# A change to a kernel

A Trainium2 kernel in raw Bass. Each change is traced through the code before it is run; then its result is given, and at the end why.

## The inputs

From the reference program:

~~~python
kernel_name = 'mk_adj_preln_d4_adj_r2_82f669'
~~~

The reference program's inputs, by name, type and shape:

~~~text
x: float32 [8, 1024, 128]
adj: int32 [8, 1024, 1024]
L0_gnn_W: float32 [256, 128]
L0_gnn_b: float32 [128]
L1_gnn_W: float32 [128, 128]
L1_gnn_a: float32 [256, 1]
L2_gnn_W: float32 [128, 128]
L2_gnn_b: float32 [128]
L2_gnn_a: float32 [4, 64]
L3_gnn_W: float32 [128, 128]
L3_gnn_a: float32 [256, 1]
~~~

## The kernel

This version passes the check below. Parts that the changes do not touch are left out, as marked.

~~~python
from contextlib import ExitStack
import concourse.bass as bass
from concourse import mybir
P = 128
F32 = mybir.dt.float32
BF16 = mybir.dt.bfloat16
I32 = mybir.dt.int32
U32 = mybir.dt.uint32
ALU = mybir.AluOpType
ACT = mybir.ActivationFunctionType
AX = mybir.AxisListType
S = 25
EPS = 1e-5
SLOPE = 0.2
RSQRT_SEED = 0x5F3759DF
STEEP = 2.0 ** 100
class Chain:
    def __init__(self, eng, sem):
        self.eng, self.sem, self.n = eng, sem, 0
    def __call__(self, ins):
        self.n += 1
        return ins.then_inc(self.sem, 1)
    def settle(self, n=None):
        self.eng.wait_ge(self.sem, self.n if n is None else n)
    def restart(self):
        self.settle()
        self.eng.sem_clear(self.sem)
        self.n = 0
def graph_layers(nc, x, adj, w0, b0, w1, a1, w2, b2, a2, w3, a3, out):
    B, N, C = x.shape
    T = N // P
    HEADS = [0, 1, a2.shape[0], 1]
    HM = max(HEADS)
    G0 = [0, 0, 1, 1 + HM]
    NG = sum(HEADS)
    GROUPS = [0, 1, 2, 1]
    A0 = [0, 0, T, 3 * T]
    NA = 4 * T
    QUAD = 4
    Q = N // QUAD
    KV = 8 * ((S + 7) // 8)
    SLOTS = 3
    ROWS = N + 1
    CH = 2
    TC = T // CH
    assert C == P and N % P == 0 and T == 8 and HM == 4 and B % 2 == 0
    H0_TURNS = (3, 5)
    def width(layer):
        return C // HEADS[layer] + 1
    def second_group(layer, i):
        if layer != 2 or not -1 <= i < T - 1:
            return []
        return [(HM // 2 + q // T, q % T) for q in range(2 * i + 3 if i >= 0 else 0, min(2 * i + 5, 2 * T))]
    ALONE = T // 2
    def shared(k, t):
        return k != G0[2] or t < ALONE
    def rough_count(k, t):
        return k * T - (k > G0[2]) * (T - ALONE) + t + 1
    NR = rough_count(NG - 1, T - 1)
    LISTS = {
        (1, -1): (3, 2), (1, 0): (4, 3), (1, 3): (5, 4), (2, -1): (6, 5), (2, 8): (7, 6), (3, -1): (None, 7),
        (3, 2): (8, None), (3, 4): (9, 8), (3, 6): (10, 9),
    }
    MAXIMA = {(1, -1): 0, (1, 5): 1, (2, 0): 2, (2, 12): 3, (3, -1): 4, (3, 0): 5, (3, 3): 6, (3, 7): 7}
    TURNS = {(1, -1): 4, (1, 1): 5, (1, 5): 6, (1, 7): 7, (3, 1): 8, (3, 3): 9, (3, 5): 10, (3, 7): 11}
    CODES = {(1, -1): 3, (1, 0): 4, (1, 3): 5, (2, -1): 6, (2, 8): 7, (3, 2): 8, (3, 4): 9, (3, 6): 10}
    HALF_NORMS = ((1, 6), (2, 12))
    EARLY = 3
    def ahead(b, t, more2):
        return [(b + 1 + t // T, t % T)] if t < T or more2 else []
    table = nc.dram_tensor("h0_table", (B * ROWS, C), F32).ap()
    table_v = table.rearrange("(b r) c -> b r c", r=ROWS)
    x_v = x.rearrange("b (t p) c -> b p t c", p=P)
    out_v = out.rearrange("b (t p) c -> b p t c", p=P)
    adj_v = adj.rearrange("b (t p) n -> b t p n", p=P)
    with ExitStack() as ctx:
        def sb(name, shape, dt=F32):
            return ctx.enter_context(nc.sbuf_tensor(name, shape, dt))
        def ps(name, shape, dt=F32):
            return ctx.enter_context(nc.psum_tensor(name, shape, dt))
        def sem(name):
            return ctx.enter_context(nc.semaphore(name))
        ident = sb("ident", [P, P])
        ident_bf = sb("ident_bf", [P, P], BF16)
        ones = sb("ones", [P, P])
# ... lines 86 to 91 left out
        b0_row = sb("b0_row", [1, C])
        wr = [None] + [sb(f"wr{l}", [P, C + 3 * HEADS[l]]) for l in (1, 2, 3)]
        wa1 = [None] + [sb(f"wa1_{l}", [P, HEADS[l], P]) for l in (1, 2, 3)]
        b2_all = sb("b2_all", [P, C + 3 * HM])
        b2_col = sb("b2_col", [P, 1])
# ... lines 97 to 107 left out
        near = sb("near", [P, KV * QUAD])
        index = sb("index", [P, T, KV], U32)
        idle = sb("idle", [1, 2])
        gathered = sb("gathered", [P, SLOTS, S * C])
        agg = sb("agg", [P, T, C])
        x_next = sb("x_next", [P, T, C])
# ... lines 114 to 116 left out
        stats = sb("stats", [P, T, 6])
        meanvar_one = sb("meanvar_one", [P, T, 2])
        meanvar = sb("meanvar", [P, B, T, 2])
# ... lines 120 to 147 left out
        room = edges[:, :, :, :].bitcast(F32).rearrange("p h t n -> p (h t n)")
        x_all = room[:, 0:B * T * C].rearrange("p (b t c) -> p b t c", b=B, t=T)
        h_all = room[:, B * T * C:2 * B * T * C].rearrange("p (b t c) -> p b t c", b=B, t=T)
        b2_row = aggT[0:1, 2 * P:2 * P + C + 3 * HM]
        w_turned = (hT[:, C:2 * C], hT[:, 2 * C:3 * C])
        ps_mask = ps("ps_mask", [P, T, P], BF16)
        ps_x = ps("ps_x", [P, 2, 512])
        ps_s = ps("ps_s", [P, 2, 512])
        ps_acc = ps("ps_acc", [P, 2, 512])
        ps_small = ps("ps_small", [P, 512])
        ps_code = ps_small[:, 512 - Q:512]
        ps_w = [ps_acc[:, 0, :], ps_acc[:, 1, :]]
        ps_wa = [ps_s[:, 0, :], ps_acc[:, 0, :], ps_acc[:, 1, :]]
        def s1_row(g):
            return (ps_s, ps_x)[g % 2][:, :, :]
        weights_in = sem("weights_in")
        consts_ready = sem("consts_ready")
        diag_ready = sem("diag_ready")
        wprep_ps = sem("wprep_ps")
        wprep_sb = sem("wprep_sb")
        weights_ready = sem("weights_ready")
        all_loaded = [sem("all_loaded0"), sem("all_loaded1")]
        x_loaded = sem("x_loaded")
        h0_loaded = sem("h0_loaded")
        table_stored = sem("table_stored")
        rows_stored = [sem("rows_stored0"), sem("rows_stored1")]
        adj_loaded = sem("adj_loaded")
        gather_done = [sem(f"gather_done{k}") for k in range(SLOTS)]
        chain_done = sem("chain_done")
        adj_cast = sem("adj_cast")
        mask_ps = sem("mask_ps")
        mask_next_ready = sem("mask_next_ready")
        mask_ready = sem("mask_ready")
        codes_ps = sem("codes_ps")
        codes_used = sem("codes_used")
        index_ready = sem("index_ready")
        idle_done = sem("idle_done")
        gather_free = sem("gather_free")
        norm_ready = sem("norm_ready")
        h_ready = sem("h_ready")
        turned_ps = sem("turned_ps")
        turned_sb = sem("turned_sb")
        sage_ps = sem("sage_ps")
        sage_used = sem("sage_used")
        wh_ps = sem("wh_ps")
        wh_sb = sem("wh_sb")
# ... lines 194 to 217 left out
        def _(sp):
            def load(dst, src):
                sp.dma_start(dst, src, allow_slow_non_contiguous=True).then_inc(weights_in, 16)
            def load_adj(b, t):
                if not (isinstance(b, int) and b * T + t == 0):
                    sp.wait_ge(adj_cast, b * T + t)
                sp.dma_start(adj_in[:, :], adj_v[b, t]).then_inc(adj_loaded, 16)
            def table_rows(b):
                return table_v[b, 0:N, :].rearrange("(t p) c -> p t c", p=P)
            def store_half(b, half):
                ts = slice(half * T // 2, (half + 1) * T // 2)
                sp.wait_ge(x_done, 2 * b + half + 1)
                sp.dma_start(out_v[b][:, ts, :], xc[:, ts, :]).then_inc(rows_stored[half], 16)
            def turn(b, more, more2):
                if more:
                    for t in range(EARLY + 3, T + EARLY + 3):
                        if t == T + EARLY - 1:
                            sp.wait_ge(turned_ps, 10 * (b + 1))
                            sp.dma_start(h[:, :, :], table_rows(b + 1)).then_inc(h0_loaded, 16)
                        for at in ahead(b, t, more2):
                            load_adj(*at)
                        if t == T + EARLY + 1:
                            store_half(b, 0)
                        if t == EARLY + 3:
                            sp.wait_ge(sage_used, 2 * b + 2)
                            sp.dma_start(x_next[:, :, :], x_v[b + 1]).then_inc(x_loaded, 16)
                else:
                    store_half(b, 0)
                store_half(b, 1)
            for g in range(2):
                for b in range(g * B // 2, (g + 1) * B // 2):
                    sp.dma_start(x_all[:, b], x_v[b]).then_inc(all_loaded[g], 16)
                if g == 0:
                    load_adj(0, 0)
            sp.wait_ge(consts_ready, 3)
            for half in range(2):
                bs = slice(half * B // 2, (half + 1) * B // 2)
                sp.dma_start(table_v[bs, N, :], aggT[bs, N - C:N]).then_inc(rows_stored[half], 16)
            for t in range(1, 4):
                load_adj(0, t)
            for b in range(B):
                sp.wait_ge(h_ready, T * (b + 1))
                sp.dma_start(table_rows(b), h_all[:, b]).then_inc(table_stored, 16)
            load(w0_sb[:, :, :], w0.rearrange("(s k) o -> k s o", k=P))
            load(b0_row[:, :], b0.rearrange("(a n) -> a n", a=1))
            load(b2_row[:, 0:C], b2.rearrange("(a n) -> a n", a=1))
            load(b2_col[:, :], b2.rearrange("(n a) -> n a", a=1))
            load(wr[1][:, 0:C], w1)
            load(wr[3][:, 0:C], w3)
            load(hT[:, 0:C], w2)
            for l, a in ((1, a1), (3, a3)):
                for s in range(2):
                    load(aggT[:, 2 * l + s:2 * l + s + 1], a[s * C:(s + 1) * C, :])
            D = C // HM
            for s in range(2):
                for g in range(HM):
                    load(aggT[g * D:(g + 1) * D, 16 + s * HM + g:17 + s * HM + g],
                         a2[g, s * D:(s + 1) * D].rearrange("(d a) -> d a", a=1))
            sp.dma_start(x_next[:, :, :], x_v[0]).then_inc(x_loaded, 16)
            sp.wait_ge(table_stored, 16 * B)
            sp.dma_start(h[:, :, :], table_rows(0)).then_inc(h0_loaded, 16)
            for t in range(4, T):
                load_adj(0, t)
            for t in range(EARLY + 3):
                load_adj(1, t)
            with sp.Fori(0, B - 2) as b:
                turn(b, True, True)
            turn(B - 2, True, False)
            turn(B - 1, False, False)
            for half in range(2):
                sp.wait_ge(rows_stored[half], 16 + 16 * B)
        @block.gpsimd
        def _(pool):
            nc.gpsimd.iota(code_base[:, :], pattern=[[-16, Q]], base=16 * Q, channel_multiplier=0,
                           allow_small_or_imprecise_dtypes=True).then_inc(diag_ready, 1)
            nc.gpsimd.memset(idle[:, :], 0.0).then_inc(diag_ready, 1)
            pool.wait_ge(diag_ready, 2)
            pool.wait_ge(consts_ready, 2)
            for m in (ident_bf, ident):
                nc.gpsimd.affine_select(out=m[:, :], in_=m[:, :], compare_op=ALU.not_equal, fill=1.0, base=0,
                                        pattern=[[-1, P]], channel_multiplier=1).then_inc(diag_ready, 1)
            nc.gpsimd.memset(quad_bits[:, :], 0.0).then_inc(diag_ready, 1)
            for k in range(QUAD):
                pool.wait_ge(diag_ready, 5 + k)
                nc.gpsimd.affine_select(out=quad_bits[:, :], in_=quad_bits[:, :], compare_op=ALU.not_equal,
                                        fill=float(8 >> k), base=-k, pattern=[[-QUAD, P // QUAD]],
                                        channel_multiplier=1).then_inc(diag_ready, 1)
            for half in range(2):
                pool.wait_ge(rows_stored[half], 16)
            pool.wait_ge(table_stored, 16 * B)
            with pool.Fori(0, B) as b:
                for t in range(T):
                    pool.wait_ge(index_ready, b * T + t + 1)
                    nc.gpsimd.tensor_tensor(idle[:, 1:2], idle[:, 0:1], idle[:, 0:1], ALU.add)\
                      .then_inc(idle_done, 1)
                    pool.wait_ge(gather_free, 1)
                    pool.wait_ge(gather_free, b * T + t + (t < 2))
                    pool.wait_ge(idle_done, b * T + t + 1)
                    for k in range(S):
                        nc.gpsimd.indirect_dma_start(
                            out=gathered[:, t % SLOTS, k * C:(k + 1) * C], out_offset=None, in_=table,
                            in_offset=bass.IndirectOffsetOnAxis(ap=index[:, t, k:k + 1], axis=0),
                        ).then_inc(gather_done[t % SLOTS], 16)
        @block.vector
        def _(dve):
            step = Chain(dve, chain_done)
            def row_stats(src, t):
                step(nc.vector.bn_stats(out=stats[:, t, :], in_=src[:, t, :]))
            def invert(bs, ts=slice(0, T)):
                v, r, q = var[:, bs, ts], rstd[:, bs, ts], root[:, bs, ts]
                step(nc.vector.tensor_scalar(v, meanvar[:, bs, ts, 1], EPS, None, ALU.add))
                step.settle()
                step(nc.vector.tensor_scalar(q.bitcast(I32), v.bitcast(I32), 1, None, ALU.logical_shift_right))
                step.settle()
                step(nc.vector.tensor_scalar(r.bitcast(I32), q.bitcast(I32), -1.0, float(RSQRT_SEED),
                                             ALU.mult, ALU.add))
                step.settle()
                for _ in range(3):
                    step(nc.vector.tensor_tensor(q, r, r, ALU.mult))
                    step.settle()
                    step(nc.vector.scalar_tensor_tensor(out=q, in0=q, scalar=-0.5, in1=v,
                                                        op0=ALU.mult, op1=ALU.mult))
                    step.settle()
                    step(nc.vector.scalar_tensor_tensor(out=r, in0=q, scalar=1.5, in1=r,
                                                        op0=ALU.add, op1=ALU.mult))
                    step.settle()
                nc.vector.scalar_tensor_tensor(out=shift[:, bs, ts], in0=meanvar[:, bs, ts, 0], scalar=-1.0, in1=r,
                                               op0=ALU.mult, op1=ALU.mult).then_inc(norm_ready, 1)
            def norm(tiles):
                step.settle()
                for t in tiles:
                    step(nc.vector.bn_aggr(out=meanvar[:, 0, t, :], in_=stats[:, t, :]))
                step.settle()
                invert(slice(0, 1), slice(tiles[0], tiles[-1] + 1))
            def largest(*pairs):
                done = [step.n for _ in pairs]
                for r in range(KV // 8):
                    for i, (src, dst) in enumerate(pairs):
                        step.settle(done[i])
                        step(nc.vector.max(out=dst[:, 8 * r:8 * r + 8], in_=src[:, :]))
                        done[i] = step.n
                    if r < KV // 8 - 1:
# ... lines 360 to 365 left out
            def list_parts(quads_of, neighbours_of):
                pairs = []
                step.settle()
                if neighbours_of:
                    b, t = neighbours_of
                    dve.wait_ge(codes_used, b * T + t + 1)
                    step(nc.vector.tensor_scalar(quad_up[:, :], top_int[:, :], 4, None, ALU.logical_shift_right))
                    up_done = step.n
                    step(nc.vector.tensor_tensor(
                        bits[:, :, :], top_int[:, :].unsqueeze(2).to_broadcast([P, KV, QUAD]),
                        bit_of[:, :].unsqueeze(1).to_broadcast([P, KV, QUAD]), ALU.bitwise_and))
                    near_v = near[:, :].rearrange("p (k q) -> p k q", q=QUAD)
                    step.settle(up_done)
                    step(nc.vector.scalar_tensor_tensor(
                        out=near_v, in0=quad_up[:, :].unsqueeze(2).to_broadcast([P, KV, QUAD]), scalar=float(QUAD),
                        in1=place[:, :].unsqueeze(1).to_broadcast([P, KV, QUAD]), op0=ALU.mult, op1=ALU.subtract))
                    near_done = step.n
                if quads_of:
                    b, t = quads_of
                    dve.wait_ge(codes_ps, b * T + t + 1)
                    step(nc.vector.scalar_tensor_tensor(out=codes[:, :], in0=ps_code, scalar=0.0,
                                                        in1=code_base[:, :], op0=ALU.is_gt, op1=ALU.mult))
                    pairs.append((codes, top))
                if neighbours_of:
                    step.settle(near_done)
                    step(nc.vector.scalar_tensor_tensor(out=near_v, in0=bits[:, :, :], scalar=0.0, in1=near_v,
                                                        op0=ALU.is_gt, op1=ALU.mult))
                    pairs.append((near, top_near))
                if quads_of:
                    step.settle(step.n - (1 if neighbours_of else 0))
                    step(nc.vector.tensor_tensor(codes[:, :], codes[:, :], ps_code, ALU.add))
                largest(*pairs)
                if quads_of:
                    nc.vector.tensor_copy(top_int[:, :], top[:, :]).then_inc(codes_used, 1)
                if neighbours_of:
                    t = neighbours_of[1]
                    nc.vector.tensor_scalar(index[:, t, :], top_near[:, :], -1.0, first_row[:, 0:1],
                                            ALU.mult, ALU.add).then_inc(index_ready, 1)
            def next_rows():
                step.settle()
                step(nc.vector.tensor_scalar(first_row[:, :], first_row[:, :], float(ROWS), None, ALU.add))
                step.settle()
            def take_maximum(b, t):
                of_slot = len(range(t % SLOTS, T, SLOTS))
                dve.wait_ge(gather_done[t % SLOTS], b * (16 * S * of_slot) + 16 * S * (t // SLOTS + 1))
                nc.vector.tensor_reduce(agg[:, t, :], gathered[:, t % SLOTS, :].rearrange("p (k c) -> p c k", k=S),
                                        AX.X, ALU.max).then_inc(gather_free, 1)
            def beside(b, layer, i, more2):
                if (layer, i) in MAXIMA:
                    take_maximum(b + 1, MAXIMA[layer, i])
                if (layer, i) in LISTS:
                    quads_of, neighbours_of = ([] if t is None else ahead(b, t, more2) for t in LISTS[layer, i])
                    if LISTS[layer, i][1] == T and neighbours_of:
                        next_rows()
                    if quads_of or neighbours_of:
                        list_parts(*(at[0] if at else None for at in (quads_of, neighbours_of)))
            def attention(b, layer, more, more2):
                H, D1 = HEADS[layer], width(layer)
                D = D1 - 1
                HT = T * H
# ... lines 426 to 429 left out
                def small(tile):
                    return tile[:, 0:HT].rearrange("p (t h) -> p t h", h=H)
                def mark_edges(g, tiles):
                    k = G0[layer] + g
                    for t in tiles:
                        dve.wait_ge(rough_ready, b * NR + rough_count(k, t if shared(k, t) else ALONE - 1))
                        if shared(k, t):
                            ins = nc.vector.tensor_tensor(edges[:, g, t, :], edges[:, g, t, :], mask[:, t, :], ALU.min)
                        else:
                            ins = nc.vector.scalar_tensor_tensor(
                                out=edges[:, g, t, :], in0=s1_row(k).rearrange("p a n -> p (a n)"),
                                scalar=minus_s2[:, t, g:g + 1], in1=mask[:, t, :],
                                op0=ALU.is_gt, op1=ALU.mult)
                        ins.then_inc(edges_ready, 1)
                dve.wait_ge(wh_sb, b * 24 + 8 * layer)
                if layer == 2:
                    step(nc.vector.tensor_tensor(wh[:, :, :], wh[:, :, :],
                                                 b2_all[:, :].unsqueeze(1).to_broadcast([P, T, C + 3 * H]), ALU.add))
                    step.settle()
                nc.vector.tensor_reduce(top_s2[:, 0:H], s2.rearrange("p t h -> p h t"), AX.X, ALU.max)\
                  .then_inc(top_ready, 1)
                nc.vector.tensor_scalar(small(s2_steep), minus_s2, -STEEP, None, ALU.mult).then_inc(steep_ready, 1)
                dve.wait_ge(top_turned, m + 1)
                step(nc.vector.tensor_reduce(top_row[0:H, :], ps_small[0:H, 0:P], AX.X, ALU.max))
                step.settle()
                nc.vector.tensor_scalar(top_diag[0:H, 0:H], ident[0:H, 0:H], top_row[0:H, 0:1], None, ALU.mult)\
                  .then_inc(top_diag_ready, 1)
                dve.wait_ge(top_spread, m + 1)
                step(nc.vector.tensor_copy(top_all[:, 0:H], ps_small[:, 0:H]))
                step.settle()
# ... lines 460 to 462 left out
                step.settle()
                nc.vector.tensor_scalar(t_neg[:, 0:HT], t_all[:, 0:HT], 0.0, None, ALU.min).then_inc(exp_in_ready, 1)
                nc.vector.tensor_scalar(t_pos[:, 0:HT], t_all[:, 0:HT], 0.0, None, ALU.max).then_inc(exp_in_ready, 1)
                dve.wait_ge(exp_ready, 2 * m + 1)
                step(nc.vector.tensor_scalar(f2n[:, 0:HT], f2[:, 0:HT], -1.0, None, ALU.mult))
                step.settle()
                cv = cols[:, 0:HT * 2 * D1].rearrange("p (t h s d) -> p t h s d", h=H, s=2, d=D1)
                whv = wh[:, :, 0:C].rearrange("p t (h d) -> p t h d", d=D)
                W = TC * H * 2 * D1
# ... lines 472 to 485 left out
                for c in range(CH):
                    dve.wait_ge(hi_ready, b * (3 * CH) + CH * (layer - 1) + c + 1)
                    nc.vector.tensor_tensor(cols[:, c * W:(c + 1) * W], cols[:, c * W:(c + 1) * W],
                                            part[:, 0, c * W:(c + 1) * W], ALU.subtract).then_inc(rest_ready, 1)
                if layer == 2:
                    mark_edges(0, range(0, 1))
                for c in range(CH):
                    dve.wait_ge(mid_ready, b * (3 * CH) + CH * (layer - 1) + c + 1)
                    dve.wait_ge(rest_ready, b * (3 * CH) + CH * (layer - 1) + c + 1)
                    step(nc.vector.tensor_tensor(part[:, 2, c * W:(c + 1) * W], cols[:, c * W:(c + 1) * W],
                                                 part[:, 1, c * W:(c + 1) * W], ALU.subtract))
                    step.settle()
                    nc.vector.tensor_scalar(
                        npart[:, :, c * W // 2:(c + 1) * W // 2].rearrange("p k (q d) -> p k q d", d=D1),
                        part[:, :, c * W:(c + 1) * W].rearrange("p k (q s d) -> p k q s d", s=2, d=D1)[:, :, :, 1, :],
                        -1.0, None, ALU.mult).then_inc(nparts_ready, 1)
                mark_edges(0, range(int(layer == 2), T))
                HG = H // GROUPS[layer]
                for g in range(1, HG):
                    mark_edges(g, range(T))
                for i in range(GROUPS[layer] * T):
# ... lines 507 to 515 left out
                    n = b * NA + A0[layer] + i
                    dve.wait_ge(acc_used, n + 1)
                    step.settle()
                    if layer == 3 and i == T // 2 + 1:
                        dve.wait_ge(x_done, 2 * b + 1)
                    pair = halves[:, i % 4 - 1:i % 4 + 1, :, 0:HG * D1]
                    nc.vector.tensor_tensor(numer[:, :, 0:HG * D1], pair[:, :, 0, :], pair[:, :, 1, :], ALU.add)\
                      .then_inc(pairs_used, 1)
                    dve.wait_ge(pairs_used, b * (NA // 2) + (A0[layer] + i + 1) // 2)
                    nv = numer[:, :, 0:HG * D1].rearrange("p k (h d) -> p k h d", d=D1)
                    step(nc.vector.reciprocal(rden[:, :, 0:HG], nv[:, :, :, D]))
# ... lines 527 to 538 left out
                    else:
                        for k in range(2):
                            for g in range(HG):
                                xs = xc[:, t - 1 + k, (g0 + g) * D:(g0 + g + 1) * D]
                                ins = nc.vector.scalar_tensor_tensor(
                                    out=xs, in0=numer[:, k, g * D1:g * D1 + D], scalar=rden[:, k, g:g + 1], in1=xs,
                                    op0=ALU.mult, op1=ALU.add)
                                if layer == 3 and k and i % (T // 2) == T // 2 - 1:
                                    ins.then_inc(x_done, 1)
# ... lines 548 to 555 left out
            def add_elu(b, pair):
                dve.wait_ge(elu_ready, b * (T // 2) + pair + 1)
                step.settle()
                xs = xc[:, 2 * pair:2 * pair + 2, :]
                step(nc.vector.scalar_tensor_tensor(out=xs, in0=y_neg[:, :, :], scalar=-1.0, in1=xs,
                                                    op0=ALU.add, op1=ALU.add))
                step.settle()
                for k in range(2):
                    row_stats(xc, 2 * pair + k)
            def turn(b, more, more2):
                dve.wait_ge(x_loaded, b * 16 + 16)
                for half in range(2):
                    tiles = range(half * 4, half * 4 + 4)
                    ts = slice(half * 4, half * 4 + 4)
                    dve.wait_ge(sage_ps, 2 * b + half + 1)
                    dve.wait_ge(rows_stored[half], b * 16 + 16)
                    nc.vector.scalar_tensor_tensor(
                        out=xc[:, ts, :], in0=ps_s[:, half, :].rearrange("p (t c) -> p t c", c=C), scalar=0.0,
                        in1=x_next[:, ts, :], op0=ALU.max, op1=ALU.add).then_inc(sage_used, 1)
                    dve.wait_ge(sage_used, 2 * b + half + 1)
                    for t in tiles:
                        row_stats(xc, t)
                    norm(tiles)
                for layer in (1, 2, 3):
                    if layer > 1:
                        norm(range(T // 2, T))
                    if more:
                        beside(b, layer, -1, more2)
                    attention(b, layer, more, more2)
            nc.vector.memset(ident[:, :], 0.0).then_inc(consts_ready, 1)
            nc.vector.memset(ident_bf[:, :], 0.0).then_inc(consts_ready, 1)
            nc.vector.memset(aggT[:, 16:N], 0.0).then_inc(consts_ready, 1)
            nc.vector.memset(first_row[:, :], float(N)).then_inc(gather_free, 2)
            step(nc.vector.memset(ones[:, :], 1.0))
            for k in range(QUAD):
                step(nc.vector.memset(bit_of[:, k:k + 1], 8 >> k))
                step(nc.vector.memset(place[:, k:k + 1], float(k)))
            step.restart()
            for g in range(2):
                dve.wait_ge(all_loaded[g], 16 * (B // 2))
                with dve.Fori(g * B // 2, (g + 1) * B // 2) as b:
                    for t in range(T):
                        step(nc.vector.bn_stats(out=stats[:, t, :], in_=x_all[:, b, t, :]))
                    step.settle()
                    for t in range(T):
                        step(nc.vector.bn_aggr(out=meanvar_one[:, t, :], in_=stats[:, t, :]))
                    step.settle()
                    step(nc.vector.tensor_copy(meanvar[:, b, :, :], meanvar_one[:, :, :]))
                    step.restart()
                invert(slice(g * B // 2, (g + 1) * B // 2))
                step.restart()
            dve.wait_ge(diag_ready, 1)
            dve.wait_ge(gather_free, 2)
            list_parts((0, 0), None)
            list_parts((0, 1), (0, 0))
            for n, l in enumerate((1, 3, 2)):
                H = HEADS[l]
                if l == 2:
                    dve.wait_ge(wprep_ps, 5)
                    step(nc.vector.tensor_copy(wr[2][:, 0:C], ps_x[:, 0, 0:C]))
                    step(nc.vector.tensor_copy(b2_row[:, C:C + 2 * H], ps_wa[2][0:1, 64:64 + 2 * H]))
                    step.settle()
                    nc.vector.scalar_tensor_tensor(
                        out=b2_row[:, C + 2 * H:C + 3 * H], in0=b2_row[:, C:C + H], scalar=-1.0,
                        in1=b2_row[:, C + H:C + 2 * H], op0=ALU.mult, op1=ALU.subtract).then_inc(wprep_sb, 1)
                    dve.wait_ge(wprep_ps, 6)
                    step(nc.vector.tensor_copy(b2_all[:, :], ps_x[:, 1, 0:C + 3 * H]))
                else:
                    dve.wait_ge(wprep_ps, 2 * n + 1)
                    nc.vector.tensor_copy(w_turned[n], ps_x[:, n, 0:C]).then_inc(wprep_sb, 1)
                    dve.wait_ge(wprep_ps, 2 * n + 2)
                step(nc.vector.tensor_copy(wr[l][:, C:C + 2 * H], ps_wa[n][:, 0:2 * H]))
                step(nc.vector.tensor_scalar(wr[l][:, C + 2 * H:C + 3 * H], ps_wa[n][:, H:2 * H],
                                             -1.0, None, ALU.mult))
                step.settle()
                for g in range(H):
                    nc.vector.tensor_scalar(wa1[l][:, g, :], ones[:, :], wr[l][:, C + g:C + g + 1], None,
                                            ALU.mult).then_inc(weights_ready, 1)
            for t in range(2, 4):
# ... lines 635 to 644 left out
            take_maximum(0, T - 1)
            step.restart()
            with dve.Fori(0, B - 2) as b:
                turn(b, True, True)
                step.restart()
            turn(B - 2, True, False)
            turn(B - 1, False, False)
        @block.scalar
        def _(act):
            def norm(src, dst, k, tiles):
                for t in tiles:
                    nc.scalar.activation(dst[:, t, :], src[:, t, :], ACT.Relu, bias=shift[:, k, t:t + 1],
                                         scale=rstd[:, k, t:t + 1]).then_inc(h_ready, 1)
            def cast_mask(b, t):
                n = b * T + t
                act.wait_ge(adj_loaded, b * (16 * T) + 16 * (t + 1))
                if not (isinstance(b, int) and n == 0):
                    act.wait_ge(mask_ps, n)
                nc.scalar.activation(adj_bf[:, :], adj_in[:, :], ACT.Copy).then_inc(adj_cast, 1)
            def keep_mask(b, t):
                act.wait_ge(mask_ps, b * T + t + 1)
                if not (isinstance(b, int) and b == 0):
                    act.wait_ge(mask_ready, (b - 1) * T + t + 1)
                nc.scalar.activation(mask_next[:, :, t * P:(t + 1) * P], ps_mask[:, :, :], ACT.Copy)\
                  .then_inc(mask_next_ready, 1)
            def keep_and_cast(b, t, more2):
                for at in ahead(b, t, more2):
                    keep_mask(*at)
                for at in ahead(b, t + 1, more2):
                    cast_mask(*at)
            def bring_forward(b, t):
                nc.scalar.activation(mask[:, :, t * P:(t + 1) * P], mask_next[:, :, t * P:(t + 1) * P], ACT.Copy)\
                  .then_inc(mask_ready, 1)
            def keep_turned(b, s, half, dst):
                act.wait_ge(turned_ps, b * 10 + 2 * s + half + 1)
                nc.scalar.activation(dst[:, half * 512:(half + 1) * 512], ps_x[:, half, :], ACT.Copy)\
                  .then_inc(turned_sb, 1)
            def rough_edges(b, k, tiles):
                layer = max(l for l in (1, 2, 3) if k >= G0[l])
                g = k - G0[layer]
                act.wait_ge(s1_ps, b * NG + k + 1)
                for t in tiles:
                    at = t * HEADS[layer] + g
                    nc.scalar.activation(edges[:, g, t, :], s1_row(k).rearrange("p a n -> p (a n)"), ACT.Relu,
                                         bias=s2_steep[:, at:at + 1], scale=STEEP).then_inc(rough_ready, 1)
            def attention(b, layer):
                H, D1 = HEADS[layer], width(layer)
                HT = T * H
                W = TC * H * 2 * D1
                if layer == 1:
                    act.wait_ge(norm_ready, b * 6 + 3)
                    norm(xc, h, 0, range(T // 2))
                keep_turned(b, layer + 1, 0, hT)
                act.wait_ge(norm_ready, b * 6 + 2 * layer + 2)
                norm(xc, h, 0, range(T // 2, T))
                keep_turned(b, layer + 1, 1, hT)
                for t in range(T):
                    act.wait_ge(wh_ps, b * 24 + 8 * (layer - 1) + t + 1)
                    nc.scalar.activation(wh[:, t, 0:C + 3 * H], ps_w[t % 2][:, 0:C + 3 * H], ACT.Copy)\
                      .then_inc(wh_sb, 1)
                act.wait_ge(steep_ready, b * 3 + layer)
                act.wait_ge(exp_in_ready, b * 6 + 2 * layer)
                nc.scalar.activation(f1[:, 0:HT], s2_rel[:, 0:HT], ACT.Exp)
                nc.scalar.activation(f2[:, 0:HT], s2_rel[:, 0:HT], ACT.Exp, scale=SLOPE)\
                  .then_inc(exp_ready, 1)
                for c in range(CH):
                    act.wait_ge(cols_ready, b * (3 * CH) + CH * (layer - 1) + c + 1)
                    nc.scalar.activation(part[:, 0, c * W:(c + 1) * W], cols[:, c * W:(c + 1) * W], ACT.Copy)\
                      .then_inc(hi_ready, 1)
# ... lines 714 to 716 left out
                for c in range(CH):
                    act.wait_ge(rest_ready, b * (3 * CH) + CH * (layer - 1) + c + 1)
                    nc.scalar.activation(part[:, 1, c * W:(c + 1) * W], cols[:, c * W:(c + 1) * W], ACT.Copy)\
                      .then_inc(mid_ready, 1)
# ... lines 721 to 725 left out
            def scale_halves(b, layer, i):
                H, D1 = HEADS[layer], width(layer)
                HG = H // GROUPS[layer]
                t, g0 = i % T, i // T * HG
                act.wait_ge(acc_ready, b * NA + A0[layer] + i + 1)
                if i >= 4 and i % 2 == 0:
                    act.wait_ge(pairs_used, b * (NA // 2) + (A0[layer] + i) // 2 - 1)
                acc = ps_acc[:, i % 2, 0:2 * HG * D1].rearrange("p (h s d) -> p h s d", h=HG, s=2)
                for g in range(HG):
# ... lines 735 to 739 left out
            def elu_exp(b, pair):
                act.wait_ge(y_neg_ready, b * (T // 2) + pair + 1)
                nc.scalar.activation(y_neg[:, :, :], y_neg[:, :, :], ACT.Exp).then_inc(elu_ready, 1)
            def turn(b, more, more2):
                keep_turned(b, 1, 1, aggT)
                for layer in (1, 2, 3):
                    for i in range(-1, GROUPS[layer] * T):
# ... lines 747 to 752 left out
                            rough_edges(b, G0[2] + g, [j])
                        scale_halves(b, layer, i)
                        if layer == 1 and i > 1 and i % 2:
                            elu_exp(b, i // 2 - 1)
                        if (layer, i - 1) in HALF_NORMS:
                            act.wait_ge(norm_ready, b * 6 + 2 * layer + 3)
                            norm(xc, h, 0, range(T // 2))
                        if more and layer == 3:
                            if i == 0:
                                act.wait_ge(mask_next_ready, b * T + 2 * T)
                            bring_forward(b + 1, i)
                            if i in H0_TURNS:
                                keep_turned(b + 1, 0, H0_TURNS.index(i), hT)
                    if layer == 1:
                        elu_exp(b, T // 2 - 1)
                if more:
                    keep_turned(b + 1, 1, 0, aggT)
            cast_mask(0, 0)
            for t in range(2):
                keep_mask(0, t)
                cast_mask(0, t + 1)
            for g in range(2):
                act.wait_ge(norm_ready, g + 1)
                with act.Fori(g * B // 2, (g + 1) * B // 2) as b:
                    norm(x_all[:, b], h_all[:, b], b, range(T))
            for t in range(2, T):
                keep_mask(0, t)
                cast_mask((t + 1) // T, (t + 1) % T)
            act.wait_ge(mask_next_ready, T)
            for t in range(T):
                bring_forward(0, t)
            for half in range(2):
                keep_turned(0, 0, half, hT)
            keep_mask(1, 0)
            cast_mask(1, 1)
            keep_turned(0, 1, 0, aggT)
            for t in range(1, EARLY + 1):
                keep_mask(1, t)
                cast_mask(1, t + 1)
            with act.Fori(0, B - 2) as b:
                turn(b, True, True)
            turn(B - 2, True, False)
            turn(B - 1, False, False)
        @block.tensor
        def _(pe):
            def turn_mask(b, t):
                n = b * T + t
                pe.wait_ge(adj_cast, n + 1)
                if not (isinstance(b, int) and n == 0):
                    pe.wait_ge(mask_next_ready, n)
                for j in range(T):
                    ins = nc.tensor.transpose(ps_mask[:, j, :], adj_bf[:, j * P:(j + 1) * P], ident_bf[:, :])
                ins.then_inc(mask_ps, 1)
            def make_codes(b, t):
                n = b * T + t
                pe.wait_ge(mask_next_ready, n + 1)
                if not (isinstance(b, int) and n == 0):
                    pe.wait_ge(codes_used, n)
                for j in range(T):
                    ins = nc.tensor.matmul(ps_code[:, j * (P // QUAD):(j + 1) * (P // QUAD)],
                                           mask_next[:, j, t * P:(t + 1) * P], quad_bits[:, :],
                                           start=True, stop=True)
                ins.then_inc(codes_ps, 1)
            def turn_features(b, s, half, src, norms=None):
                if s:
                    pe.wait_ge(turned_sb, b * 10 + 2 * s + half - 1)
                for t in range(4 * half, 4 * half + 4):
                    if norms is not None:
                        pe.wait_ge(h_ready, norms + t + 1)
                    ins = nc.tensor.transpose(ps_x[:, half, t % 4 * P:(t % 4 + 1) * P], src[:, t, :], ident[:, :])
                ins.then_inc(turned_ps, 1)
            def turn_early(b, k):
                if k == 0:
                    pe.wait_ge(h0_loaded, b * 16 + 16)
                if k == 2:
                    pe.wait_ge(gather_free, b * T + T // 2 + 2)
                turn_features(b, k // 2, k % 2, (h, h, agg)[k])
            def sage_part(s, t, src, stop):
                o = ps_s[:, t // 4, t % 4 * P:(t % 4 + 1) * P]
                return nc.tensor.matmul(o, src[:, t * P:(t + 1) * P], w0_sb[:, s, :], start=False, stop=stop,
                                        skip_group_check=True)
            def sage_bias():
                for t in range(T):
                    nc.tensor.matmul(ps_s[:, t // 4, t % 4 * P:(t % 4 + 1) * P], ones[0:1, :], b0_row[:, :],
                                     start=(t % 4 == 0), stop=False, skip_group_check=True)
            def sage_h(b):
                pe.wait_ge(turned_sb, b * 10 + 2)
                for t in range(T):
                    sage_part(0, t, hT, stop=False)
            def sage(b):
                pe.wait_ge(gather_free, b * T + T + 2)
                turn_features(b, 1, 1, agg)
                for half in range(2):
                    pe.wait_ge(turned_sb, b * 10 + 3 + half)
                    for t in range(4 * half, 4 * half + 4):
                        ins = sage_part(1, t, aggT, stop=(t % 4 == 3))
                    ins.then_inc(sage_ps, 1)
            def beside(b, layer, i, more2):
                if (layer, i) in CODES:
                    if i == 0:
                        pe.wait_ge(exp_in_ready, b * 6 + 2 * layer)
                    for at in ahead(b, CODES[layer, i], more2):
                        make_codes(*at)
                if (layer, i) in TURNS:
                    for at in ahead(b, TURNS[layer, i], more2):
                        turn_mask(*at)
            def attention(b, layer, more, more2):
                H, D1 = HEADS[layer], width(layer)
                m = b * 3 + (layer - 1)
                WW = C + 3 * H
                def spread_s1(g):
                    k = G0[layer] + g
                    for half in range(2):
                        ins = nc.tensor.matmul(s1_row(k)[:, half, :], wa1[layer][:, g, :],
                                               hT[:, half * 512:(half + 1) * 512], start=True, stop=True)
                    ins.then_inc(s1_ps, 1)
# ... lines 869 to 895 left out
                WJ = 2 * H * D1
                HG = H // GROUPS[layer]
# ... lines 898 to 925 left out
            def turn(b, more, more2):
                sage(b)
                for layer in (1, 2, 3):
                    if more:
                        beside(b, layer, -1, more2)
                    attention(b, layer, more, more2)
                if more:
                    turn_early(b + 1, 2)
                    sage_h(b + 1)
# ... lines 935 to 971 left out
_INS = ['x', 'adj', 'L0_gnn_W', 'L0_gnn_b', 'L1_gnn_W', 'L1_gnn_a', 'L2_gnn_W', 'L2_gnn_b', 'L2_gnn_a', 'L3_gnn_W',
        'L3_gnn_a']
_OUTS = [((8, 1024, 128), 'float32')]
def kernel(**inputs):
# ... lines 976 to 981 left out
    for name in _INS:
        a = _np.ascontiguousarray(inputs[name])
        arrays[f"in_{name}_dram"] = a
        args.append(nc.dram_tensor(f"in_{name}_dram", a.shape, _mybir.dt.from_np(a.dtype), kind="ExternalInput").ap())
    for i, (shape, dtype) in enumerate(_OUTS):
        dt = _mybir.dt.from_np(_np.dtype(dtype))
        args.append(nc.dram_tensor(f"out_{i}_dram", shape, dt, kind="ExternalOutput").ap())
# ... lines 989 to 993 left out
~~~

## The check

Each version is built for the chip and then run in the instruction-level simulator with its race detector on. The run must end, and the outputs must be finite and agree with the reference within bounds. A version can fail by a data race, a semaphore race, a deadlock, NaN or inf, wrong values, a read of memory that it has not written, or a refusal by the build. The simulator fills memory that was never written with NaN and refuses most reads of bytes that still belong to an earlier tile.

## Change 1, to the kernel above

~~~diff
--- before.py
+++ after.py
@@ -61,7 +61,7 @@
         (1, -1): (3, 2), (1, 0): (4, 3), (1, 3): (5, 4), (2, -1): (6, 5), (2, 8): (7, 6), (3, -1): (None, 7),
         (3, 2): (8, None), (3, 4): (9, 8), (3, 6): (10, 9),
     }
-    MAXIMA = {(1, -1): 0, (1, 5): 1, (2, 0): 2, (2, 12): 3, (3, -1): 4, (3, 0): 5, (3, 3): 6, (3, 7): 7}
+    MAXIMA = {(1, -1): 0, (1, 5): 1, (2, 0): 2, (2, 9): 3, (3, -1): 4, (3, 0): 5, (3, 3): 6, (3, 7): 7}
     TURNS = {(1, -1): 4, (1, 1): 5, (1, 5): 6, (1, 7): 7, (3, 1): 8, (3, 3): 9, (3, 5): 10, (3, 7): 11}
     CODES = {(1, -1): 3, (1, 0): 4, (1, 3): 5, (2, -1): 6, (2, 8): 7, (3, 2): 8, (3, 4): 9, (3, 6): 10}
     HALF_NORMS = ((1, 6), (2, 12))
@@ -166,10 +166,10 @@
         wprep_ps = sem("wprep_ps")
         wprep_sb = sem("wprep_sb")
         weights_ready = sem("weights_ready")
-        all_loaded = [sem("all_loaded0"), sem("all_loaded1")]
+        all_loaded = [sem("first_loaded"), sem("others_loaded")]
         x_loaded = sem("x_loaded")
         h0_loaded = sem("h0_loaded")
-        table_stored = sem("table_stored")
+        table_stored = [sem("first_stored"), sem("others_stored")]
         rows_stored = [sem("rows_stored0"), sem("rows_stored1")]
         adj_loaded = sem("adj_loaded")
         gather_done = [sem(f"gather_done{k}") for k in range(SLOTS)]
@@ -244,20 +244,23 @@
                 else:
                     store_half(b, 0)
                 store_half(b, 1)
-            for g in range(2):
-                for b in range(g * B // 2, (g + 1) * B // 2):
-                    sp.dma_start(x_all[:, b], x_v[b]).then_inc(all_loaded[g], 16)
-                if g == 0:
+            def store_table(b):
+                sp.wait_ge(h_ready, T * (b + 1))
+                sp.dma_start(table_rows(b), h_all[:, b]).then_inc(table_stored[min(b, 1)], 16)
+            for b in range(B):
+                sp.dma_start(x_all[:, b], x_v[b]).then_inc(all_loaded[min(b, 1)], 16)
+                if b == 0:
                     load_adj(0, 0)
             sp.wait_ge(consts_ready, 3)
             for half in range(2):
                 bs = slice(half * B // 2, (half + 1) * B // 2)
                 sp.dma_start(table_v[bs, N, :], aggT[bs, N - C:N]).then_inc(rows_stored[half], 16)
-            for t in range(1, 4):
-                load_adj(0, t)
-            for b in range(B):
-                sp.wait_ge(h_ready, T * (b + 1))
-                sp.dma_start(table_rows(b), h_all[:, b]).then_inc(table_stored, 16)
+            load_adj(0, 1)
+            store_table(0)
+            load_adj(0, 2)
+            load_adj(0, 3)
+            for b in range(1, B):
+                store_table(b)
             load(w0_sb[:, :, :], w0.rearrange("(s k) o -> k s o", k=P))
             load(b0_row[:, :], b0.rearrange("(a n) -> a n", a=1))
             load(b2_row[:, 0:C], b2.rearrange("(a n) -> a n", a=1))
@@ -274,7 +277,7 @@
                     load(aggT[g * D:(g + 1) * D, 16 + s * HM + g:17 + s * HM + g],
                          a2[g, s * D:(s + 1) * D].rearrange("(d a) -> d a", a=1))
             sp.dma_start(x_next[:, :, :], x_v[0]).then_inc(x_loaded, 16)
-            sp.wait_ge(table_stored, 16 * B)
+            sp.wait_ge(table_stored[0], 16)
             sp.dma_start(h[:, :, :], table_rows(0)).then_inc(h0_loaded, 16)
             for t in range(4, T):
                 load_adj(0, t)
@@ -302,22 +305,29 @@
                 nc.gpsimd.affine_select(out=quad_bits[:, :], in_=quad_bits[:, :], compare_op=ALU.not_equal,
                                         fill=float(8 >> k), base=-k, pattern=[[-QUAD, P // QUAD]],
                                         channel_multiplier=1).then_inc(diag_ready, 1)
+            def gather(rows, t):
+                for k in range(S):
+                    nc.gpsimd.indirect_dma_start(
+                        out=gathered[:, t % SLOTS, k * C:(k + 1) * C], out_offset=None, in_=rows,
+                        in_offset=bass.IndirectOffsetOnAxis(ap=index[:, t, k:k + 1], axis=0),
+                    ).then_inc(gather_done[t % SLOTS], 16)
             for half in range(2):
                 pool.wait_ge(rows_stored[half], 16)
-            pool.wait_ge(table_stored, 16 * B)
-            with pool.Fori(0, B) as b:
+            pool.wait_ge(table_stored[0], 16)
+            for t in range(T):
+                pool.wait_ge(index_ready, t + 1)
+                pool.wait_ge(gather_free, max(t, 2))
+                gather(table[0:ROWS, :], t)
+            pool.wait_ge(table_stored[1], 16 * (B - 1))
+            with pool.Fori(1, B) as b:
                 for t in range(T):
                     pool.wait_ge(index_ready, b * T + t + 1)
                     nc.gpsimd.tensor_tensor(idle[:, 1:2], idle[:, 0:1], idle[:, 0:1], ALU.add)\
                       .then_inc(idle_done, 1)
                     pool.wait_ge(gather_free, 1)
                     pool.wait_ge(gather_free, b * T + t + (t < 2))
-                    pool.wait_ge(idle_done, b * T + t + 1)
-                    for k in range(S):
-                        nc.gpsimd.indirect_dma_start(
-                            out=gathered[:, t % SLOTS, k * C:(k + 1) * C], out_offset=None, in_=table,
-                            in_offset=bass.IndirectOffsetOnAxis(ap=index[:, t, k:k + 1], axis=0),
-                        ).then_inc(gather_done[t % SLOTS], 16)
+                    pool.wait_ge(idle_done, (b - 1) * T + t + 1)
+                    gather(table, t)
         @block.vector
         def _(dve):
             step = Chain(dve, chain_done)
@@ -590,24 +600,28 @@
             for k in range(QUAD):
                 step(nc.vector.memset(bit_of[:, k:k + 1], 8 >> k))
                 step(nc.vector.memset(place[:, k:k + 1], float(k)))
-            step.restart()
-            for g in range(2):
-                dve.wait_ge(all_loaded[g], 16 * (B // 2))
-                with dve.Fori(g * B // 2, (g + 1) * B // 2) as b:
-                    for t in range(T):
-                        step(nc.vector.bn_stats(out=stats[:, t, :], in_=x_all[:, b, t, :]))
-                    step.settle()
-                    for t in range(T):
-                        step(nc.vector.bn_aggr(out=meanvar_one[:, t, :], in_=stats[:, t, :]))
-                    step.settle()
-                    step(nc.vector.tensor_copy(meanvar[:, b, :, :], meanvar_one[:, :, :]))
-                    step.restart()
-                invert(slice(g * B // 2, (g + 1) * B // 2))
-                step.restart()
+            def table_stats(b):
+                for t in range(T):
+                    step(nc.vector.bn_stats(out=stats[:, t, :], in_=x_all[:, b, t, :]))
+                step.settle()
+                for t in range(T):
+                    step(nc.vector.bn_aggr(out=meanvar_one[:, t, :], in_=stats[:, t, :]))
+                step.settle()
+                step(nc.vector.tensor_copy(meanvar[:, b, :, :], meanvar_one[:, :, :]))
+                step.settle()
+            dve.wait_ge(all_loaded[0], 16)
+            table_stats(0)
+            invert(slice(0, 1))
             dve.wait_ge(diag_ready, 1)
             dve.wait_ge(gather_free, 2)
             list_parts((0, 0), None)
             list_parts((0, 1), (0, 0))
+            dve.wait_ge(all_loaded[1], 16 * (B - 1))
+            step.restart()
+            with dve.Fori(1, B) as b:
+                table_stats(b)
+                step.restart()
+            invert(slice(1, B))
             for n, l in enumerate((1, 3, 2)):
                 H = HEADS[l]
                 if l == 2:
@@ -771,10 +785,11 @@
             for t in range(2):
                 keep_mask(0, t)
                 cast_mask(0, t + 1)
-            for g in range(2):
-                act.wait_ge(norm_ready, g + 1)
-                with act.Fori(g * B // 2, (g + 1) * B // 2) as b:
-                    norm(x_all[:, b], h_all[:, b], b, range(T))
+            act.wait_ge(norm_ready, 1)
+            norm(x_all[:, 0], h_all[:, 0], 0, range(T))
+            act.wait_ge(norm_ready, 2)
+            with act.Fori(1, B) as b:
+                norm(x_all[:, b], h_all[:, b], b, range(T))
             for t in range(2, T):
                 keep_mask(0, t)
                 cast_mask((t + 1) // T, (t + 1) % T)
~~~

### Trace

1. The diff, hunk by hunk.
- `MAXIMA`: tile 3's maximum moves from (2,12) to (2,9). It touches `agg`, `gathered` slot 0, `gather_done[0]` and `gather_free`.
- Semaphores: `all_loaded` is renamed and split 1 / B-1. `table_stored` becomes a pair.
- SP start: the loads of `x_all` are split 1 / B-1. The order becomes `load_adj(0, 1)`, `store_table(0)`, `load_adj(0, 2)`, `load_adj(0, 3)`, then the other stores.
- SP later: the load of `h` waits on `table_stored[0]` at 16.
- Pool: `gather(rows, t)` is factored out. Batch 0 is unrolled, reads `table[0:ROWS, :]` and has no `idle` add. Then comes a wait on `table_stored[1]` and a loop over 1..B-1 with `idle_done` rebased.
- Vector: `table_stats(b)`; batch 0's statistics and inversion come first, then the two `list_parts` calls, then the other seven batches.
- Scalar: `norm` of batch 0 after `norm_ready` 1, the rest after 2.

2. `MAXIMA`. Does (2,9) ask for a gather that cannot have started? Tile 3's index comes from `(1, 0): (4, 3)`, well before layer 2. The gather of (b+1, 3) waits for `gather_free` at (b+1)*8+3. With 2 initial counts this means tile 0 of that batch has been taken, and it is taken at (1,-1). Tile order 0, 1, 2, 3 is kept, since (2,0) precedes (2,9). The write to `agg[:, 3, :]` for b+1 falls after the same turn's wait on `sage_ps`, which PE signals after its transposes of `agg` for b. This place closes.

3. Load counts. With B = 8, `all_loaded[min(b, 1)]` receives 16 on entry 0 and 7*16 = 112 on entry 1. Vector waits for 16 and for `16 * (B - 1)` = 112. Each wait is for the full total, so no partial count among DMAs in flight can satisfy it. `table_stored` follows the same split: 16 and 112, both full totals. These counts close.

4. SP's new order against Scalar. SP now issues:
- loads of `x_all`, with `load_adj(0, 0)` after the first (`adj_loaded` to 16);
- `sp.wait_ge(consts_ready, 3)`, met by Vector's first three memsets, then the two row stores;
- `load_adj(0, 1)`: waits `adj_cast` 1, brings `adj_loaded` to 32;
- `store_table(0)`: `sp.wait_ge(h_ready, T * (b + 1))`, that is 8;
- only then `load_adj(0, 2)`, which would bring `adj_loaded` to 48.
The question is whether Scalar can bring `h_ready` to 8 with `adj_loaded` at 32.

5. Scalar by hand. `cast_mask(0, 0)` waits for `adj_loaded` 16 and raises `adj_cast` to 1. Then `for t in range(2)`:
- t = 0: `keep_mask(0, 0)` waits for `mask_ps` 1. `cast_mask(0, 1)` waits for `adj_loaded` 16*(1+1) = 32, which SP's second load gives, and for `mask_ps` 1. `adj_cast` becomes 2.
- t = 1: `keep_mask(0, 1)` waits for `mask_ps` 2. `cast_mask(0, 2)` executes `act.wait_ge(adj_loaded, b * (16 * T) + 16 * (t + 1))` with t = 2, that is 48.
Only after this do `act.wait_ge(norm_ready, 1)` and `norm(x_all[:, 0], h_all[:, 0], 0, range(T))` follow, and those eight activations are the first increments of `h_ready`.

6. The cycle. SP waits for `h_ready` 8 before issuing the third adjacency load. Scalar waits for `adj_loaded` 48, which needs that load, before its first `norm`. Could another source raise either count? In the printed lines `adj_loaded` is raised only in `load_adj`, which is local to SP's function. `h_ready` is raised only in Scalar's `norm`. The values also admit no early pass: two loads give exactly 32, and 32 is below 48. Can Scalar pass over the blocked wait to reach the norm? The Trainium skill gives each engine its own instruction stream and states that ScalarE's queue is strict FIFO; the wait stands ahead in program order.

7. Check against the version before. There `for t in range(1, 4): load_adj(0, t)` stood ahead of every `h_ready` wait. Loads (0,2) and (0,3) needed only `adj_cast` 2 and 3. `adj_cast` 2 comes from `cast_mask(0, 1)` and 3 from `cast_mask(0, 2)`, both before the norms, so that order had no cycle. The new order puts the store between loads 1 and 2, while the Scalar loop, shown as context in the diff, still runs two trips.

8. What the others do meanwhile. Vector's `table_stats(0)` needs only `all_loaded[0]`; each dependent pass has a `step.settle()` before it. `invert(slice(0, 1))` raises `norm_ready` to 1, so that is not what blocks Scalar. `list_parts((0, 0), None)` and `list_parts((0, 1), (0, 0))` need codes from masks 0 and 1, which Scalar keeps before stalling; PE's start-up order is among the lines left out, but nothing there can issue `load_adj` or a `norm`. Vector's later loop reads only `x_all` and statistics, and `invert(slice(1, B))` after it increments `norm_ready` to 2; Scalar is still at `adj_loaded` 48. Pool waits for `table_stored[0]` 16, which needs `store_table(0)`, and stops as well.

9. Pool's batch 0, had it been reached. The waits `max(t, 2)` give 2, 2, 2, 3, ..., 7; at t = 3 a value of 3 means tile 0 was taken, freeing slot 0. `table[0:ROWS, :]` starts at row 0 and covers rows 0..N, and row N is the store waited for through `rows_stored`. The rebased `(b - 1) * T + t + 1` matches adds that begin at b = 1. No count fault appears here.

10. Could a race or a build refusal be met before the stall? The new operands keep their engines; what changes in shape is a slice of the DRAM table at offset 0 and the batch slices that `invert` takes. The `x_all` loads are waited in full, and batch 0's `meanvar`, `var` and `rstd` entries are disjoint from the slices used for 1..7. The shared `stats` and `meanvar_one` are settled between uses. Nothing printed fails earlier.

11. Weighing. One fault is certain on every schedule: SP at `h_ready` 8 and Scalar at `adj_loaded` 48 wait on each other from the first batch. The forecast is a deadlock in the start-up, before any table row is stored for the gathers.

Verdict before the run: it deadlocks (chance of passing: 2 in 100).

### Result

The version deadlocked.

~~~text
DeadlockException: Deadlock detected!
simulate(): machine quiescent with 43 timeline(s) still parked — deadlock:
  core 0 I-1830: parked on SemWait { wait: SyncWait { sync_type: semaphore, id: 103, ant_name: Some("wprep_ps"), wait_mode: sem_ge_imm, wait_value: Some(1), wait_reg: None }, receive_overhead_ns: 7 }
  core 0 I-290: parked on SemWait { wait: SyncWait { sync_type: semaphore, id: 110, ant_name: Some("first_stored"), wait_mode: sem_ge_imm, wait_value: Some(16), wait_reg: None }, receive_overhead_ns: 8 }
  core 0 I-5001: parked on SemWait { wait: SyncWait { sync_type: semaphore, id: 114, ant_name: Some("adj_loaded"), wait_mode: sem_ge_imm, wait_value: Some(48), wait_reg: None }, receive_overhead_ns: 4 }
[cut]
~~~

## Trying a fix

Steps 4 to 6 found this: I-5001 is Scalar at `adj_loaded` 48, and I-290, on `first_stored` 16, awaits SP's blocked `store_table(0)`. The message is cut before SP's wait. Issuing `load_adj(0, 2)` before that store supplies 48 without delaying Scalar's casts.

~~~diff
--- before.py
+++ after.py
@@ -257,6 +257,6 @@
                 sp.dma_start(table_v[bs, N, :], aggT[bs, N - C:N]).then_inc(rows_stored[half], 16)
             load_adj(0, 1)
+            load_adj(0, 2)
             store_table(0)
-            load_adj(0, 2)
             load_adj(0, 3)
             for b in range(1, B):
~~~

`load_adj(0, 2)` needs only `adj_cast` 2, which precedes the norms, so Scalar passes 48 and reaches `h_ready` 8. `load_adj(0, 3)` then has `adj_cast` 3. Vector already stood at `wprep_ps` 1, beyond both list builds and `norm_ready` 2, so PE's start-up supplied those codes. The main risk is a fault hidden later: the split table stores, the unrolled gathers or the earlier maximum. Batch 1's first maximum orders the remaining stores before `edges` is reused. Chance of passing: 84 in 100.

The patched version passed the check.

The run confirms the reordering: the start-up completes, and the unrolled gathers, the split counts and the move of tile 3's maximum pass together, though none was tested alone. The patched version was not run on a chip. The patch cures the cycle. It gives up only issuing batch 0's table store ahead of `load_adj(0, 2)`. That Vector was the waiter at `wprep_ps` is likely: some of the code around it is left out.

## Why change 1 failed

The deciding rule comes from the code: a wait must not stand ahead of an instruction that the wait itself needs, through another engine. The Trainium skill's page on PSUM adds that ScalarE's queue is strict FIFO. Before the change, the whole of `for t in range(1, 4)` was issued ahead of any `h_ready` wait. A chip would hang on the same semaphore waits (not run).

The trace in hindsight. Step 6 decided it, with the values from steps 4 and 5. The closing words of step 11 are false: the two row stores that step 4 lists put row N of every batch into the table before the stall, so what is missing is rows 0 to N-1. Step 8 left PE's start-up order unseen and reached its conclusion without it. Step 9 found no count fault in Pool's batch 0. The failing run never reached that form, but the patched version keeps it and passed. It also keeps the `MAXIMA` move, the split counts and `table[0:ROWS, :]`, so the simulator raised nothing against them together. The trace named no second fault, and none showed.

To carry over. When a store that waits on another engine's result is moved ahead of loads on the same queue, list every wait that engine must pass before it makes the result, and check that the loads meeting those waits are issued before the store.
